# A change to a kernel

A Trainium2 kernel in raw Bass. Each change is traced through the code before it is run; then its result is given, and at the end why.

## The inputs

The reference program's inputs, by name, type and shape:

~~~text
L0_attn_x: float32 [8, 256, 128]
L0_attn_Wq: float32 [128, 128]
L0_attn_Wk: float32 [128, 128]
L0_attn_Wv: float32 [128, 128]
L0_attn_Wo: float32 [128, 128]
L0_attn_lq1: float32 [8]
L0_attn_lk1: float32 [8]
L0_attn_lq2: float32 [8]
L0_attn_lk2: float32 [8]
L0_ffn_Wr: float32 [128, 8]
L0_ffn_br: float32 [8]
L0_ffn_W1: float32 [8, 128, 512]
L0_ffn_b1: float32 [8, 512]
L0_ffn_g1: float32 [8, 512]
L0_ffn_be1: float32 [8, 512]
L0_ffn_W2: float32 [8, 512, 128]
L0_ffn_b2: float32 [8, 128]
L0_ffn_g2: float32 [8, 128]
L0_ffn_be2: float32 [8, 128]
~~~

## The kernel

This version passes the check below. Parts that the changes do not touch are left out, as marked.

~~~python
from contextlib import ExitStack
import math
import concourse.bass as bass
from concourse import mybir
F32 = mybir.dt.float32
BF16 = mybir.dt.bfloat16
I32 = mybir.dt.int32
U32 = mybir.dt.uint32
ALU = mybir.AluOpType
ACT = mybir.ActivationFunctionType
X = mybir.AxisListType.X
P = 128
BATCH, SEQ, DIM = 8, 256, 128
TOK = BATCH * SEQ
TT = TOK // P
NE, TOPK, FF = 8, 2, 512
FC = FF // P
SLOT_TILES = TOPK * TOK // P + NE - 1
EPS = 1e-5
BIG = 3.0e38
HEADS, HD, SUB = 8, 8, 16
VD = DIM // HEADS
# ... lines 23 to 29 stand in the diff
    def __call__(self, ins):
        ins.then_inc(self.sem, 1)
        self.n += 1
        self.eng.wait_ge(self.sem, self.n)
class LoopSteps:
    def __init__(self, eng, sem):
        self.eng, self.sem, self.base, self.n = eng, sem, 0, 0
    def start(self, base):
        self.base, self.n = base, 0
    def __call__(self, ins):
        ins.then_inc(self.sem, 1)
        self.n += 1
        self.eng.wait_ge(self.sem, self.base + self.n)
def build(nc, x, Wq, Wk, Wv, Wo, lq1, lk1, lq2, lk2, Wr, br, W1, b1, g1, be1, W2, b2, g2, be2, out, stages=("f1", "at", "f2")):
    with ExitStack() as ctx:
        def sb(name, shape, dt=F32):
            return ctx.enter_context(nc.sbuf_tensor(name, shape, dt))
        def sem(name):
            return ctx.enter_context(nc.semaphore(name))
        bank = [ctx.enter_context(nc.psum_tensor(f"bank{i}", [P, 512], F32)) for i in range(3)]
        quad = ctx.enter_context(nc.psum_tensor("quad", [P, 4, 512], F32))
        bank += [quad[:, i, :] for i in range(4)]
        bank.append(ctx.enter_context(nc.psum_tensor("bank7", [P, 512], F32)))
        xn_dram = nc.dram_tensor("xn_scratch", [TOK, DIM], F32).ap()
        y_dram = nc.dram_tensor("y_scratch", [SLOT_TILES * P, DIM], F32).ap()
        xs = sb("xs", [P, TT, DIM])
        xn = sb("xn", [P, TT, DIM])
# ... lines 57 to 70 left out
        ident = sb("ident", [P, P])
# ... lines 72 to 74 left out
        before = sb("before", [P, P], BF16)
# ... lines 76 to 93 left out
        gate = sb("gate", [P, TOPK, TT])
# ... lines 95 to 99 left out
        tri = sb("tri", [P, NE, NE])
        rank = sb("rank", [P, TT, NE])
        posf = sb("posf", [P, TOPK * TT])
        posi = sb("posi", [P, TOPK * TT], I32)
# ... lines 104 to 110 stand in the diff
        slot_t = sb("slot_t", [P, 40])
        slot_u = sb("slot_u", [P, 40], U32)
        ecmp = sb("ecmp", [1, 40, NE])
        eidf = sb("eidf", [1, 40])
# ... lines 115 to 124 left out
        st2 = sb("st2", [P, 2, 6])
        mv2 = sb("mv2", [P, 2, 2])
        sd2 = sb("sd2", [P, 2, 1])
# ... lines 128 to 134 stand in the diff
        s_ld_w1 = sem("s_ld_w1")
        s_bc = sem("s_bc")
        s_ld_a = sem("s_ld_a")
# ... lines 138 to 151 left out
        ident16 = sb("ident16", [P, P], BF16)
        mask_q = sb("mask_q", [P, P], BF16)
        mask_k = sb("mask_k", [P, P], BF16)
        neg_half = sb("neg_half", [P, 32])
        wrow = sb("wrow", [P, 4, DIM])
        wqkvo = sb("wqkvo", [P, 4, DIM])
# ... lines 158 to 161 left out
        neg_lam = sb("neg_lam", [P, 1])
        ast = sb("ast", [P, 2, 6])
        amv = sb("amv", [P, 2, 2])
        ave = sb("ave", [P, 2])
        ars = sb("ars", [P, 2])
        axn = sb("axn", [P, 2, DIM])
        axT = sb("axT", [P, 2 * P])
        qk = sb("qk", [P, 2, 2, DIM])
        part = sb("part", [P, 3, 2, 2 * DIM], BF16)
        q6 = sb("q6", [P, 2 * SUB, SLOTS, HD], BF16)
        k6 = sb("k6", [P, 2 * SUB, SLOTS, HD], BF16)
        vaug = sb("vaug", [P, 2, HEADS, VD + 1])
        kT = sb("kT", [P, HEADS, 2 * P], BF16)
        qT = sb("qT", [P, HEADS, 2 * P], BF16)
        qmT = sb("qmT", [P, HEADS, 2 * P], BF16)
        mx = sb("mx", [P, 2 * SUB])
        mpart = sb("mpart", [P, 3, 2 * SUB], BF16)
        prob = sb("prob", [P, 2, 2, 3 * P])
        rsum = sb("rsum", [P, 2, SUB])
        ow = sb("ow", [P, 2, SUB, VD])
        od = sb("od", [P, 2, HEADS, VD])
# ... lines 183 to 195 stand in the diff
        def moe_sync(sp, S, last):
            sp.wait_ge(S["xn"], TT)
            sp.dma_start(xn_dram.rearrange("(t p) d -> p t d", p=P), xn[:]).then_inc(S["xnst"], 16)
            def store(n, i, u):
                sp.wait_ge(S["yf"], n + 1)
                sp.dma_start(y_dram[bass.ds(n * P, P), :], yo[:, u, :]).then_inc(S[f"yst{u}"], 16)
            with sp.Fori(0, (SLOT_TILES - 1) // 2) as i:
# ... lines 203 to 210 left out
        def moe_gpsimd(pool, S):
            pool.wait_ge(S["xnst"], 16)
            pool.wait_ge(S["slot"], 1)
            def gather(n, i, u):
                pool.indirect_dma_start(out=xg[:, u, :], out_offset=None, in_=xn_dram,
                                        in_offset=bass.IndirectOffsetOnAxis(ap=slot_u[:, n:n + 1] if isinstance(n, int) else slot_u[:, bass.ds(n, 1)], axis=0)
                                        ).then_inc(S[f"xg{u}"], 16)
            def finish(n, i, u):
                e = pool.value_load(eid[0:1, bass.ds(n, 1)], min_val=0, max_val=NE - 1)
                pool.wait_ge(S["yn"], n + 1)
                if not (isinstance(n, int) and n < 2):
                    pool.wait_ge(S[f"yst{u}"], i * 16)
                pool.tensor_tensor(yo[:, u, :], yn[:, u, :], g2b[:, bass.ds(e * DIM, DIM)], ALU.mult).then_inc(S["lpool"], 1)
                pool.wait_ge(S["lpool"], n + 1)
                pool.tensor_tensor(yo[:, u, :], yo[:, u, :], be2b[:, bass.ds(e * DIM, DIM)], ALU.add).then_inc(S["yf"], 1)
            pool.wait_ge(S["eid"], 1)
            for n in range(4):
                gather(n, 0, n)
            for n in range(SLOT_TILES):
                if n + 4 < SLOT_TILES:
                    pool.wait_ge(S["xTp"], n + 1)
                    gather(n + 4, 0, n % 4)
# ... lines 233 to 248 stand in the diff
            for g in range(4):
                act.wait_ge(S["xnTp"], g + 1)
                if g:
                    act.wait_ge(S["lgp"], g)
                act.copy(xnT[:], bank[g % 2][:].rearrange("p (a b) -> p a b", a=4)).then_inc(S["xnTc"], 1)
            act.wait_ge(S["top"], 1)
            act.activation(gden[:], mw[:], ACT.Exp).then_inc(S["gexp"], 1)
            def copy_xT(m, u):
                act.wait_ge(S["xTp"], m + 1)
                if not (isinstance(m, int) and m < 2):
                    act.wait_ge(S["h"], m - 1)
                act.copy(xT[:, u, :], bank[0][:, 0:P]).then_inc(S["xTc"], 1)
            def relu(m, u):
                act.wait_ge(S["h"], m + 1)
                if not (isinstance(m, int) and m < 2):
                    act.wait_ge(S["hTp"], m - 1)
                    act.wait_ge(S["bn"], m - 1)
                act.activation(hh[:, u, :], bank[1 + u][:], ACT.Relu).then_inc(S["relu"], 1)
# ... lines 267 to 272 left out
            def body(n, u, do_x=True, do_h=True, lag=True):
                act.wait_ge(S["hTp"], n + 1)
                if not (isinstance(n, int) and n < 2):
                    act.wait_ge(S["A"], n - 1)
# ... lines 277 to 286 stand in the diff
            relu(0, 0)
            sqrt1(0, 0)
            body(0, 0, lag=False)
            body(1, 1)
            with act.Fori(1, (SLOT_TILES - 3) // 2) as i:
                for u in range(2):
                    body(i * 2 + u, u)
            for n in range(SLOT_TILES - 3, SLOT_TILES):
                body(n, n % 2, do_x=n + 2 < SLOT_TILES, do_h=n + 1 < SLOT_TILES)
            sqrt2(SLOT_TILES - 1, (SLOT_TILES - 1) % 2)
        def moe_tensor(pe, S, first):
            pe.wait_ge(s_const, NCONST)
            for g in range(4):
# ... lines 300 to 302 left out
                for j in range(4):
                    last = pe.transpose(bank[g % 2][:, j * P:(j + 1) * P], xn[:, 4 * g + j, :], ident[:])
                last.then_inc(S["xnTp"], 1)
                pe.wait_ge(S["xnTc"], g + 1)
                for j in range(4):
                    t = 4 * g + j
                    last = pe.matmul(bank[2][:, t * NE:(t + 1) * NE], xnT[:, j, :], wrs[:], start=True, stop=True)
# ... lines 310 to 318 left out
            for t in range(TT):
                last = pe.matmul(bank[4][:, 0:NE], ones16[:], picked[:, t, :], start=(t == 0), stop=(t == TT - 1))
            last.then_inc(S["rankp"], 1)
            for c in range(TOPK * TT):
                if c % 8 == 0:
                    pe.wait_ge(S["oh"], c // 8 + 1)
                last = pe.matmul(bank[5][:, 0:80], oh_lo[:, c, :], oh_hi[:, c, :, :], start=(c == 0), stop=(c == TOPK * TT - 1))
# ... lines 326 to 380 left out
        def moe_vector(dve, S, step, first):
# ... lines 382 to 397 left out
            for k in range(TOPK):
                src = lg if k == 0 else lg2
# ... lines 400 to 407 left out
            dve.tensor_tensor(mw[:], m12[:, 1, :], m12[:, 0, :], ALU.subtract).then_inc(S["top"], 1)
# ... lines 409 to 412 left out
            step(dve.tensor_tensor(tri[:], e_lt[:], ntile[:, None, :].to_broadcast([P, NE, NE]), ALU.mult))
            step(dve.tensor_reduce(start[:], tri[:], X, ALU.add))
            step(dve.tensor_tensor(end[:], start[:], ntile[:], ALU.add))
            step(dve.scalar_tensor_tensor(rank[:], start[:, None, :].to_broadcast([P, TT, NE]), float(P),
                                          bank[3][:, 0:TT * NE].rearrange("p (a b) -> p a b", b=NE), ALU.mult, ALU.add))
            for k in range(TOPK):
# ... lines 419 to 425 stand in the diff
            for q in range(4):
                c = slice(8 * q, 8 * q + 8)
                step(dve.tensor_tensor(oh_lo[:, c, :], lo_f[:, c, None].to_broadcast([P, 8, P]),
                                       lo_iota[:, None, :].to_broadcast([P, 8, P]), ALU.is_equal))
                step(dve.tensor_tensor(oh_hi[:, c, 1, :], hi_f[:, c, None].to_broadcast([P, 8, 40]),
                                       tile_iota[:, None, :].to_broadcast([P, 8, 40]), ALU.is_equal))
                step(dve.tensor_tensor(oh_hi[:, c, 0, :], oh_hi[:, c, 1, :],
                                       tcol[:, c, None].to_broadcast([P, 8, 40]), ALU.mult))
                dve.tensor_scalar(oh_hi[:, c, 1, :], oh_hi[:, c, 1, :], row_id[:], None, ALU.mult).then_inc(S["oh"], 1)
# ... lines 435 to 444 left out
            dve.tensor_tensor(gate[:, 1, :], gate[:, 0, :], gden[:], ALU.mult).then_inc(S["gate"], 1)
            if first:
                weights_vector(dve, step)
            ls = LoopSteps(dve, S["lstep"])
            PER = 4
# ... lines 450 to 497 left out
            with dve.Fori(2, (SLOT_TILES - 1) // 2) as i:
                for u in range(2):
                    body(i * 2 + u, u)
# ... lines 501 to 646 stand in the diff
            dve.wait_ge(A["lame"], 1)
# ... lines 648 to 718 stand in the diff
            step(dve.tensor_tensor(b1lo[:], b1s[:], b1hi[:, 0, :], ALU.subtract))
            step(dve.tensor_copy(b1hi[:, 1, :], b1lo[:]))
            step(dve.tensor_tensor(b1lo[:], b1lo[:], b1hi[:, 1, :], ALU.subtract))
# ... lines 722 to 728 left out
            for h in range(2):
                dve.wait_ge(s_mean, h + 1)
                for a in range(4):
                    e = 4 * h + a
                    ins = dve.tensor_tensor(w2cv[:, e], w2cv[:, e],
# ... lines 734 to 737 left out
        def weights_tensor(pe):
            pe.wait_ge(s_colc, 1)
            pe.wait_ge(s_ld_w2, 16)
            for h in range(2):
                for a in range(4):
# ... lines 743 to 747 left out
                    last = pe.matmul(o, ones[0:1, :], b2row[:, e * DIM:(e + 1) * DIM], start=False, stop=True)
            last.then_inc(s_b2m, 1)
            w2cv = w2c[:].rearrange("p (a c d) -> p a c d", a=NE, c=FC)
            for h in range(2):
                pe.wait_ge(s_w2g, h + 1)
                for c in range(FC):
                    last = pe.matmul(bank[1 + h][:].rearrange("p (a d) -> p a d", d=DIM), mean_w[:],
# ... lines 755 to 757 left out
        hold = sb("hold", [1, 2])
        gpad = sb("gpad", [1, 2])
# ... lines 760 to 779 left out
        def _(pool):
            st = Steps(pool, s_pool)
# ... lines 782 to 793 left out
            pool.iota(first_w[:], pattern=[[-1, NE]], base=NE, **io).then_inc(s_const, 1)
            pool.iota(lo_iota[:], pattern=[[1, P]], base=0, **io).then_inc(s_const, 1)
            pool.iota(tile_iota[:], pattern=[[1, 40]], base=0, **io).then_inc(s_const, 1)
            pool.iota(tcol[:], pattern=[[0, TOPK], [1, TT]], base=0, **io).then_inc(s_const, 1)
            pool.iota(row_id[:], pattern=[[0, 1]], base=0, channel_multiplier=1, allow_small_or_imprecise_dtypes=True).then_inc(s_const, 1)
            pool.wait_ge(s_const, 10)
            st(pool.tensor_copy(ident16[:], ident[:]))
            st(pool.memset(mask_q[:], 0.0))
            pool.affine_select(out=mask_k[:], in_=mask_q[:], compare_op=ALU.is_ge, fill=-BIG, base=0,
                               pattern=[[1, P]], channel_multiplier=-1).then_inc(s_const, 1)
# ... lines 804 to 809 stand in the diff
            pool.memset(k6[:, :, MAXSLOT, 0:3], 1.0).then_inc(s_const, 1)
            pool.memset(vaug[:, :, :, VD:VD + 1], 1.0).then_inc(s_const, 1)
            pool.wait_ge(s_const, 15)
            pool.dma_start(brb[:], br.rearrange("(o a) -> o a", o=1).to_broadcast([P, NE])).then_inc(s_bc, 16)
            pool.dma_start(g2b[:], g2.rearrange("(o a) d -> o (a d)", o=1).to_broadcast([P, NE * DIM])).then_inc(s_bc, 16)
            pool.dma_start(be2b[:], be2.rearrange("(o a) d -> o (a d)", o=1).to_broadcast([P, NE * DIM])).then_inc(s_bc, 16)
# ... lines 816 to 819 left out
            for h in range(2):
                pool.tensor_tensor(w2c[:].rearrange("p (a d) -> p a d", d=DIM)[:, 16 * h:16 * h + 16, :],
                                  w2s[:, 4 * h:4 * h + 4].rearrange("p a c d -> p (a c) d"),
                                  cols[:, 16 * h:16 * h + 16, None].to_broadcast([P, 16, DIM]), ALU.mult).then_inc(s_w2g, 1)
            for j, w in enumerate((lq1, lk1, lq2, lk2)):
# ... lines 825 to 832 stand in the diff
            for k in stages:
                att_scalar(act) if k == "at" else moe_scalar(act, sems[k])
        @block.tensor
        def _(pe):
            pe.wait_ge(s_ld_w, 16 * 6)
            pe.wait_ge(s_const, NCONST)
            pe.transpose(bank[6][:, 0:96], rows[:], ident[0:96, 0:96]).then_inc(s_cols, 1)
            for n, k in enumerate(stages):
                att_tensor(pe) if k == "at" else moe_tensor(pe, sems[k], n == 0)
        @block.vector
        def _(dve):
# ... lines 844 to 851 stand in the diff
STAGES = ("f1", "at", "f2")
def kernel(**inputs):
    import numpy as _np
# ... lines 855 to 867 left out
~~~

## The check

Each version is built for the chip and then run in the instruction-level simulator with its race detector on. The run must end, and the outputs must be finite and agree with the reference within bounds. A version can fail by a data race, a semaphore race, a deadlock, NaN or inf, wrong values, a read of memory that it has not written, or a refusal by the build. The simulator fills memory that was never written with NaN and refuses most reads of bytes that still belong to an earlier tile.

## Change 1, to the kernel above

~~~diff
--- before.py
+++ after.py
@@ -23,7 +23,7 @@
 SLOTS, MAXSLOT = 8, 6
 LAMBDA_INIT = 0.8 - 0.6 * math.exp(-0.3 * 6)
 GUARD = 2.0 ** 60
-ATT_STEPS = 26
+FRONT_STEPS, BACK_STEPS = 16, 7
 class Steps:
     def __init__(self, eng, sem):
         self.eng, self.sem, self.n = eng, sem, 0
@@ -104,7 +104,7 @@
         hi_i = sb("hi_i", [P, TOPK * TT], I32)
         hi_f = sb("hi_f", [P, TOPK * TT])
         lo_f = sb("lo_f", [P, TOPK * TT])
-        posu = sb("posu", [P, TOPK * TT], U32)
+        posu = sb("posu", [P, TOPK, TT + 2], U32)
         oh_lo = sb("oh_lo", [P, TOPK * TT, P], BF16)
         oh_hi = sb("oh_hi", [P, TOPK * TT, 2, 40], BF16)
         tcol = sb("tcol", [P, TOPK * TT])
@@ -128,7 +128,8 @@
         r2 = sb("r2", [P, 2, 1])
         yn = sb("yn", [P, 2, DIM])
         yo = sb("yo", [P, 2, DIM])
-        yg = sb("yg", [P, 4, TOPK, DIM])
+        yg = sb("yg", [P, 2, TOPK, DIM])
+        idx = sb("idx", [P, TOPK, 2], U32)
         s_ld_x = sem("s_ld_x")
         s_ld_w = sem("s_ld_w")
         s_ld_w2 = sem("s_ld_w2")
@@ -183,13 +184,14 @@
         osq = sb("osq", [P, 2, HEADS, VD])
         oms = sb("oms", [P, 2 * HEADS])
         orr = sb("orr", [P, 2 * HEADS])
+        vnew = sb("vnew", [P, 2, DIM])
         oT = sb("oT", [P, 2 * P])
         a_names = ("wT wTc lam lame laml var rs xn xTp xTc proj qkv clamp part kcopy qcopy kTp kTc qTp qTc s smax mparts "
-                   "qmTp qmTc st prob o on msq rms onorm oTp oTc res step").split()
+                   "qmTp qmTc st prob o on msq rms onorm oTp oTc res fstep bstep vc vaug x2").split()
         A = {n: sem(f"at_{n}") for n in a_names} if "at" in stages else {}
         names = ("x_ready mv sd rstd xn xnst xnTp xnTc lgp lg top gexp gate picked rankp pos oh slotp slot eid "
                  "xg0 xg1 xg2 xg3 xTp xTc h relu bn mv1 sq1 hTp hTa hTb A ya mv2 sq2 yn yf yst0 yst1 "
-                 "yg0 yg1 yg2 yg3 comb lstep lpool").split()
+                 "yg0 yg1 idx comb lstep lpool").split()
         sems = {k: {n: sem(f"{k}_{n}") for n in names} for k in stages if k != "at"}
         block = ctx.enter_context(nc.Block())
         NCONST = 16
@@ -233,16 +235,18 @@
                 if n:
                     finish(n - 1, (n - 1) // 2, (n - 1) % 2)
             finish(SLOT_TILES - 1, (SLOT_TILES - 1) // 2, 0)
+        def combine_gpsimd(pool, S):
             pool.wait_ge(S["yst0"], 16 * ((SLOT_TILES + 1) // 2))
             pool.wait_ge(S["yst1"], 16 * (SLOT_TILES // 2))
-            for t in range(TT):
-                if t >= 4:
-                    pool.wait_ge(S["comb"], t - 3)
-                for k in range(TOPK):
-                    c = k * TT + t
-                    pool.indirect_dma_start(out=yg[:, t % 4, k, :], out_offset=None, in_=y_dram,
-                                            in_offset=bass.IndirectOffsetOnAxis(ap=posu[:, c:c + 1], axis=0)
-                                            ).then_inc(S[f"yg{t % 4}"], 16)
+            def turn(b, waited=False):
+                if not waited:
+                    pool.wait_ge(S["idx"], b + 1)
+                for u in range(2):
+                    for k in range(TOPK):
+                        pool.indirect_dma_start(out=yg[:, u, k, :], out_offset=None, in_=y_dram,
+                                                in_offset=bass.IndirectOffsetOnAxis(ap=idx[:, k, u:u + 1], axis=0)
+                                                ).then_inc(S[f"yg{u}"], 16)
+            return turn
         def moe_scalar(act, S):
             act.wait_ge(S["mv"], TT)
             act.activation(sdev[:], mv[:, :, 1], ACT.Sqrt, bias=eps_c[:]).then_inc(S["sd"], 1)
@@ -277,10 +281,11 @@
                 act.copy(hT[:, u, 0:256], bank[3][:, 0:256]).then_inc(S["hTa"], 1)
                 if do_x:
                     copy_xT(n + 2, u)
+                if do_h:
+                    relu(n + 1, 1 - u)
                 if lag:
                     sqrt2(n - 1, 1 - u)
                 if do_h:
-                    relu(n + 1, 1 - u)
                     sqrt1(n + 1, 1 - u)
             copy_xT(0, 0)
             copy_xT(1, 1)
@@ -419,7 +424,7 @@
                 step(dve.tensor_tensor(eq[:], oh[:, k], rank[:], ALU.mult))
                 step(dve.tensor_reduce(posf[:, k * TT:(k + 1) * TT], eq[:], X, ALU.add))
             step(dve.tensor_copy(posi[:], posf[:]))
-            dve.tensor_copy(posu[:], posf[:]).then_inc(S["pos"], 1)
+            dve.tensor_copy(posu[:, :, 0:TT], posf[:].rearrange("p (k t) -> p k t", k=TOPK)).then_inc(S["pos"], 1)
             step(dve.tensor_scalar(hi_i[:], posi[:], 7, None, ALU.arith_shift_right))
             step(dve.tensor_copy(hi_f[:], hi_i[:]))
             step(dve.scalar_tensor_tensor(lo_f[:], hi_f[:], -float(P), posf[:], ALU.mult, ALU.add))
@@ -501,146 +506,182 @@
             body(SLOT_TILES - 1, 0, do_h=False)
             y_part(SLOT_TILES - 1, 0)
             y_norm(SLOT_TILES - 1, 0)
-            base = TT + PER * SLOT_TILES
-            for t in range(TT):
-                dve.wait_ge(S[f"yg{t % 4}"], 32 * (t // 4 + 1))
-                dve.scalar_tensor_tensor(xs[:, t, :], yg[:, t % 4, 0, :], gate[:, 0, t:t + 1], xs[:, t, :],
-                                         ALU.mult, ALU.add).then_inc(S["lstep"], 1)
-                dve.wait_ge(S["lstep"], base + t + 1)
-                dve.scalar_tensor_tensor(xs[:, t, :], yg[:, t % 4, 1, :], gate[:, 1, t:t + 1], xs[:, t, :],
-                                         ALU.mult, ALU.add).then_inc(S["comb"], 1)
-        def att_gpsimd(pool):
-            with pool.Fori(0, BATCH) as b:
-                pool.wait_ge(A["var"], b + 1)
-                pool.tensor_tensor(ars[:], ave[:], neg_half[:, 0:2], ALU.pow).then_inc(A["rs"], 1)
-                pool.wait_ge(A["part"], b + 1)
-                pool.tensor_tensor(gpad[:, 1:2], neg_half[0:1, 0:1], neg_half[0:1, 0:1], ALU.mult)
-                for j, at in ((0, slice(0, 4, 3)), (0, slice(5, 6)), (1, slice(1, 5, 3)), (2, slice(2, 3))):
-                    n = len(range(*at.indices(8)))
-                    last = pool.tensor_copy(k6[:, :, at, :], part[:, j, 1, :].rearrange("p (a e) -> p a e", e=HD)[:, :, None, :]
-                                            .to_broadcast([P, 2 * SUB, n, HD]))
-                last.then_inc(A["kcopy"], 1)
-                pool.wait_ge(A["msq"], b + 1)
-                pool.tensor_tensor(orr[:], oms[:], neg_half[:, 0:2 * HEADS], ALU.pow).then_inc(A["rms"], 1)
+        def combine_vector(dve, S, base):
+            def next_index(b):
+                dve.tensor_copy(idx[:], posu[:, :, bass.ds(b * 2, 2)]).then_inc(S["idx"], 1)
+            def turn(b):
+                for k in range(TOPK):
+                    for u in range(2):
+                        if k == 0:
+                            dve.wait_ge(S[f"yg{u}"], b * 32 + 32)
+                        else:
+                            dve.wait_ge(S["lstep"], b * 2 + (base + u + 1))
+                        ins = dve.scalar_tensor_tensor(
+                            xs[:, bass.ds(b * 2 + u, 1), :].rearrange("p a e -> p (a e)"), yg[:, u, k, :],
+                            gate[:, k:k + 1, bass.ds(b * 2 + u, 1)].rearrange("p a e -> p (a e)"),
+                            xs[:, bass.ds(b * 2 + u, 1), :].rearrange("p a e -> p (a e)"), ALU.mult, ALU.add)
+                        ins.then_inc(S["lstep" if k == 0 else "comb"], 1)
+                dve.wait_ge(S["comb"], b * 2 + 2)
+            return next_index, turn
+        def turns(eng, turn):
+            turn(0, True, False)
+            with eng.Fori(1, BATCH) as t:
+                turn(t, True, True)
+            turn(BATCH, False, True)
+        def att_gpsimd(pool, gather):
+            def turn(t, front, back):
+                if front:
+                    pool.wait_ge(A["var"], t + 1)
+                    pool.tensor_tensor(ars[:], ave[:], neg_half[:, 0:2], ALU.pow).then_inc(A["rs"], 1)
+                    gather(t + 1, waited=True)
+                if back:
+                    pool.wait_ge(A["msq"], t)
+                    pool.tensor_tensor(orr[:], oms[:], neg_half[:, 0:2 * HEADS], ALU.pow).then_inc(A["rms"], 1)
+            gather(0)
+            turns(pool, turn)
         def att_scalar(act):
             act.wait_ge(A["wT"], 1)
             act.copy(wqkvo[:].rearrange("p a b -> p (a b)"), bank[7][:]).then_inc(A["wTc"], 1)
             act.wait_ge(A["lam"], 1)
             act.activation(lam_e[:], lam_s[:], ACT.Exp).then_inc(A["lame"], 1)
-            with act.Fori(0, BATCH) as b:
-                act.wait_ge(A["xTp"], b + 1)
-                act.copy(axT[:], bank[0][:, 0:2 * P]).then_inc(A["xTc"], 1)
-                for u in range(2):
-                    act.wait_ge(A["proj"], b * 2 + u + 1)
-                    act.activation(qk[:, 0, u, :], bank[1][:, 0:DIM], ACT.Copy, scale=HD ** -0.5)
-                    act.copy(qk[:, 1, u, :], bank[1][:, DIM:2 * DIM])
-                    act.copy(vaug[:, u, :, 0:VD], bank[1][:, 2 * DIM:3 * DIM].rearrange("p (a e) -> p a e", e=VD)).then_inc(A["qkv"], 1)
-                for u in range(2):
-                    act.wait_ge(A["kTp"], b * 2 + u + 1)
-                    act.copy(kT[:, :, u * P:u * P + P], bank[2][:].bitcast(BF16).rearrange("p (a e) -> p a e", e=P)).then_inc(A["kTc"], 1)
-                for u in range(2):
-                    act.wait_ge(A["qmTp"], b * 2 + u + 1)
-                    act.copy(qmT[:, :, u * P:u * P + P], bank[2][:].bitcast(BF16).rearrange("p (a e) -> p a e", e=P)).then_inc(A["qmTc"], 1)
+            def turn(t, front, back):
+                c = t - 1
+                if back:
+                    for u, bk in enumerate((2, 0)):
+                        act.wait_ge(A["qmTp"], c * 2 + u + 1)
+                        act.copy(qmT[:, :, u * P:u * P + P], bank[bk][:].bitcast(BF16).rearrange("p (a e) -> p a e", e=P)).then_inc(A["qmTc"], 1)
                 for g in range(HEADS):
-                    act.wait_ge(A["st"], b * 8 + g + 1)
-                    if g >= 2:
-                        act.wait_ge(A["o"], b * 8 + g - 1)
-                    act.activation(prob[:, g % 2], quad[:, g % 2 * 2:g % 2 * 2 + 2, 0:3 * P], ACT.Exp).then_inc(A["prob"], 1)
-                act.wait_ge(A["oTp"], b + 1)
-                act.copy(oT[:], bank[1][:, 0:2 * P]).then_inc(A["oTc"], 1)
+                    if back:
+                        act.wait_ge(A["st"], c * 8 + g + 1)
+                        if g >= 2:
+                            act.wait_ge(A["o"], c * 8 + g - 1)
+                        act.activation(prob[:, g % 2], quad[:, g % 2 * 2:g % 2 * 2 + 2, 0:3 * P], ACT.Exp).then_inc(A["prob"], 1)
+                    if front and g == 1:
+                        act.wait_ge(A["xTp"], t + 1)
+                        act.copy(axT[:], bank[1][:, 0:2 * P]).then_inc(A["xTc"], 1)
+                    if front and g in (3, 4):
+                        u = g - 3
+                        act.wait_ge(A["proj"], t * 2 + u + 1)
+                        act.activation(qk[:, 0, u, :], bank[1][:, 0:DIM], ACT.Copy, scale=HD ** -0.5)
+                        act.copy(qk[:, 1, u, :], bank[1][:, DIM:2 * DIM]).then_inc(A["qkv"], 1)
+                        if u == 0:
+                            act.copy(vnew[:, 0, :], bank[1][:, 2 * DIM:3 * DIM]).then_inc(A["vc"], 1)
+                        else:
+                            act.copy(vnew[:, 1, :], bank[1][:, 2 * DIM:3 * DIM]).then_inc(A["vc"], 1)
+                if front:
+                    for u in range(2):
+                        act.wait_ge(A["kTp"], t * 2 + u + 1)
+                        act.copy(kT[:, :, u * P:u * P + P], quad[:, u, :].bitcast(BF16).rearrange("p (a e) -> p a e", e=P)).then_inc(A["kTc"], 1)
+                    for u in range(2):
+                        act.wait_ge(A["qTp"], t * 2 + u + 1)
+                        act.copy(qT[:, :, u * P:u * P + P], quad[:, 2 + u, :].bitcast(BF16).rearrange("p (a e) -> p a e", e=P)).then_inc(A["qTc"], 1)
+                if back:
+                    act.wait_ge(A["oTp"], c + 1)
+                    act.copy(oT[:], bank[1][:, 0:2 * P]).then_inc(A["oTc"], 1)
+            turns(act, turn)
         def att_tensor(pe):
             pe.wait_ge(s_ld_a, 80)
             for j in range(4):
                 last = pe.transpose(bank[7][:, j * P:(j + 1) * P], wrow[:, j, :], ident[:])
             last.then_inc(A["wT"], 1)
-            def turn8(src, u):
+            pe.wait_ge(A["wTc"], 1)
+            def turn8(src, u, dst):
                 for hp in range(HEADS):
-                    last = pe.transpose(bank[2 + 0 if src is not q6 else 2][:].bitcast(BF16)[:, hp * P:hp * P + P],
+                    last = pe.transpose(dst.bitcast(BF16)[:, hp * P:hp * P + P],
                                         src[:, u * SUB + 2 * hp:u * SUB + 2 * hp + 2].rearrange("p a s e -> p (a s e)"), ident16[:])
                 return last
-            with pe.Fori(0, BATCH) as b:
-                pe.wait_ge(A["xn"], b + 1)
-                for u in range(2):
-                    last = pe.transpose(bank[0][:, u * P:u * P + P], axn[:, u, :], ident[:])
-                last.then_inc(A["xTp"], 1)
-                pe.wait_ge(A["xTc"], b + 1)
-                for u in range(2):
+            def scores(b, n):
+                u, h0, per = (0, 8 * n, 4) if n < 2 else (1, 4 * (n - 2), 2)
+                w = (u + 1) * P
+                if n >= 2:
+                    pe.wait_ge(A["smax"], b * 6 + n - 1)
+                for a in range(per):
+                    hs = [(h, slice(64 * (h % 2), 64 * (h % 2) + MAXSLOT * HD), quad[:, n % 2 * 2 + h % 2, a * w:(a + 1) * w])
+                          for h in (h0 + 2 * a, h0 + 2 * a + 1)]
                     if u:
-                        pe.wait_ge(A["qkv"], b * 2 + 1)
-                    pe.matmul(bank[1][:, 0:3 * DIM], axT[:, u * P:u * P + P], wqkvo[:, 0:3, :], start=True, stop=True).then_inc(A["proj"], 1)
-                pe.wait_ge(A["kcopy"], b + 1)
-                for u in range(2):
-                    if u:
-                        pe.wait_ge(A["kTc"], b * 2 + 1)
-                    turn8(k6, u).then_inc(A["kTp"], 1)
-                pe.wait_ge(A["kTc"], b * 2 + 2)
-                pe.wait_ge(A["qcopy"], b + 1)
-                for u in range(2):
-                    if u:
-                        pe.wait_ge(A["qTc"], b * 2 + 1)
-                    turn8(q6, u).then_inc(A["qTp"], 1)
-                pe.wait_ge(A["qTc"], b * 2 + 2)
-                for n in range(6):
-                    u, h0, per = (0, 8 * n, 4) if n < 2 else (1, 4 * (n - 2), 2)
-                    w = (u + 1) * P
-                    if n >= 2:
-                        pe.wait_ge(A["smax"], b * 6 + n - 1)
-                    for a in range(per):
-                        hs = [(h, slice(64 * (h % 2), 64 * (h % 2) + MAXSLOT * HD), quad[:, n % 2 * 2 + h % 2, a * w:(a + 1) * w])
-                              for h in (h0 + 2 * a, h0 + 2 * a + 1)]
-                        if u:
-                            for h, r, o in hs:
-                                pe.matmul(o[:, 0:P], qT[r, h // 2, P:2 * P], kT[r, h // 2, 0:P], start=True, stop=True)
                         for h, r, o in hs:
-                            pe.matmul(o[:, w - P:w], ident16[:], mask_q[:], start=True, stop=False)
-                        for h, r, o in hs:
-                            last = pe.matmul(o[:, w - P:w], qT[r, h // 2, u * P:u * P + P], kT[r, h // 2, u * P:u * P + P],
-                                             start=False, stop=True)
-                    last.then_inc(A["s"], 1)
-                pe.wait_ge(A["mparts"], b + 1)
-                for u in range(2):
-                    if u:
-                        pe.wait_ge(A["qmTc"], b * 2 + 1)
-                    turn8(q6, u).then_inc(A["qmTp"], 1)
-                pe.wait_ge(A["qmTc"], b * 2 + 2)
-                def scores_t(g):
-                    if g >= 2:
-                        pe.wait_ge(A["prob"], b * 8 + g - 1)
-                    hs = [(slice(64 * p, 64 * p + 64), quad[:, g % 2 * 2 + p, :]) for p in range(2)]
-                    for r, o in hs:
-                        pe.matmul(o[:, P:2 * P], kT[r, g, 0:P], qmT[r, g, P:2 * P], start=True, stop=True)
-                    for r, o in hs:
-                        pe.matmul(o.rearrange("p (a e) -> p a e", e=2 * P)[:, :, 0:P], ident16[:],
-                                  mask_k[:, None, :].to_broadcast([P, 2, P]), start=True, stop=False)
-                    for r, o in hs:
-                        pe.matmul(o[:, 0:P], kT[r, g, 0:P], qmT[r, g, 0:P], start=False, stop=False)
-                    for r, o in hs:
-                        last = pe.matmul(o[:, 2 * P:3 * P], kT[r, g, P:2 * P], qmT[r, g, P:2 * P], start=False, stop=True)
-                    last.then_inc(A["st"], 1)
-                def values(g):
-                    pe.wait_ge(A["prob"], b * 8 + g + 1)
-                    v0, v1 = (vaug[:, u, g, :] for u in range(2))
-                    for p in range(2):
-                        c = slice((2 * g + p) * (VD + 1), (2 * g + p + 1) * (VD + 1))
-                        pr = prob[:, g % 2, p, :]
-                        pe.matmul(bank[7][:, c], pr[:, 0:P], v0, start=True, stop=True)
-                        pe.matmul(bank[0][:, c], pr[:, P:2 * P], v0, start=True, stop=False)
-                        last = pe.matmul(bank[0][:, c], pr[:, 2 * P:3 * P], v1, start=False, stop=True)
-                    last.then_inc(A["o"], 1)
+                            pe.matmul(o[:, 0:P], qT[r, h // 2, P:2 * P], kT[r, h // 2, 0:P], start=True, stop=True)
+                    for h, r, o in hs:
+                        pe.matmul(o[:, w - P:w], ident16[:], mask_q[:], start=True, stop=False)
+                    for h, r, o in hs:
+                        last = pe.matmul(o[:, w - P:w], qT[r, h // 2, u * P:u * P + P], kT[r, h // 2, u * P:u * P + P],
+                                         start=False, stop=True)
+                last.then_inc(A["s"], 1)
+            def scores_t(b, g):
+                if g >= 2:
+                    pe.wait_ge(A["prob"], b * 8 + g - 1)
+                hs = [(slice(64 * p, 64 * p + 64), quad[:, g % 2 * 2 + p, :]) for p in range(2)]
+                for r, o in hs:
+                    pe.matmul(o[:, P:2 * P], kT[r, g, 0:P], qmT[r, g, P:2 * P], start=True, stop=True)
+                for r, o in hs:
+                    pe.matmul(o.rearrange("p (a e) -> p a e", e=2 * P)[:, :, 0:P], ident16[:],
+                              mask_k[:, None, :].to_broadcast([P, 2, P]), start=True, stop=False)
+                for r, o in hs:
+                    pe.matmul(o[:, 0:P], kT[r, g, 0:P], qmT[r, g, 0:P], start=False, stop=False)
+                for r, o in hs:
+                    last = pe.matmul(o[:, 2 * P:3 * P], kT[r, g, P:2 * P], qmT[r, g, P:2 * P], start=False, stop=True)
+                last.then_inc(A["st"], 1)
+            def values(b, g):
+                pe.wait_ge(A["prob"], b * 8 + g + 1)
+                v0, v1 = (vaug[:, u, g, :] for u in range(2))
+                for p in range(2):
+                    c = slice((2 * g + p) * (VD + 1), (2 * g + p + 1) * (VD + 1))
+                    pr = prob[:, g % 2, p, :]
+                    pe.matmul(bank[7][:, c], pr[:, 0:P], v0, start=True, stop=True)
+                    pe.matmul(bank[0][:, c], pr[:, P:2 * P], v0, start=True, stop=False)
+                    last = pe.matmul(bank[0][:, c], pr[:, 2 * P:3 * P], v1, start=False, stop=True)
+                last.then_inc(A["o"], 1)
+            def turn(t, front, back):
+                c = t - 1
+                if back:
+                    pe.wait_ge(A["mparts"], c + 1)
+                    turn8(q6, 0, bank[2][:]).then_inc(A["qmTp"], 1)
+                    turn8(q6, 1, bank[0][:]).then_inc(A["qmTp"], 1)
+                    pe.wait_ge(A["qmTc"], c * 2 + 2)
+                    pe.wait_ge(A["vaug"], c + 1)
                 for g in range(HEADS + 1):
-                    if g < HEADS:
-                        scores_t(g)
-                    if g:
-                        values(g - 1)
-                pe.wait_ge(A["onorm"], b + 1)
-                for u in range(2):
-                    last = pe.transpose(bank[1][:, u * P:u * P + P], od[:, u].rearrange("p a e -> p (a e)"), ident[:])
-                last.then_inc(A["oTp"], 1)
-                pe.wait_ge(A["oTc"], b + 1)
-                for u in range(2):
-                    last = pe.matmul(bank[1][:, (2 + u) * P:(3 + u) * P], oT[:, u * P:u * P + P], wqkvo[:, 3, :], start=True, stop=True)
-                last.then_inc(A["res"], 1)
-        def att_vector(dve, step):
+                    if back and g < HEADS:
+                        scores_t(c, g)
+                    if back and g:
+                        values(c, g - 1)
+                    if front and g == 0:
+                        pe.wait_ge(A["xn"], t + 1)
+                        for u in range(2):
+                            last = pe.transpose(bank[1][:, u * P:u * P + P], axn[:, u, :], ident[:])
+                        last.then_inc(A["xTp"], 1)
+                    if front and g in (2, 3):
+                        u = g - 2
+                        if u == 0:
+                            pe.wait_ge(A["xTc"], t + 1)
+                        else:
+                            pe.wait_ge(A["vc"], t * 2 + 1)
+                        pe.matmul(bank[1][:, 0:3 * DIM], axT[:, u * P:u * P + P], wqkvo[:, 0:3, :], start=True, stop=True).then_inc(A["proj"], 1)
+                if front:
+                    pe.wait_ge(A["kcopy"], t + 1)
+                    for u in range(2):
+                        turn8(k6, u, quad[:, u, :]).then_inc(A["kTp"], 1)
+                    for u in range(2):
+                        turn8(q6, u, quad[:, 2 + u, :]).then_inc(A["qTp"], 1)
+                    pe.wait_ge(A["qTc"], t * 2 + 2)
+                    for n in range(3):
+                        scores(t, n)
+                if back:
+                    pe.wait_ge(A["onorm"], c + 1)
+                    for u in range(2):
+                        last = pe.transpose(bank[1][:, u * P:u * P + P], od[:, u].rearrange("p a e -> p (a e)"), ident[:])
+                    last.then_inc(A["oTp"], 1)
+                if front:
+                    scores(t, 3)
+                    scores(t, 4)
+                if back:
+                    pe.wait_ge(A["oTc"], c + 1)
+                    for u in range(2):
+                        last = pe.matmul(bank[1][:, (2 + u) * P:(3 + u) * P], oT[:, u * P:u * P + P], wqkvo[:, 3, :], start=True, stop=True)
+                    last.then_inc(A["res"], 1)
+                if front:
+                    scores(t, 5)
+            turns(pe, turn)
+        def att_vector(dve, step, next_index, combine):
             dve.wait_ge(s_ld_a, 80)
             step(dve.tensor_tensor(lam_p[:], lam_in[:, 0:4:2, :], lam_in[:, 1:4:2, :], ALU.mult))
             dve.tensor_reduce(lam_s[:], lam_p[:], X, ALU.add).then_inc(A["lam"], 1)
@@ -648,71 +689,112 @@
             step(dve.tensor_tensor(neg_lam[:], lam_e[:, 1:2], lam_e[:, 0:1], ALU.subtract))
             step(dve.tensor_scalar(neg_lam[:], neg_lam[:], -LAMBDA_INIT, None, ALU.add))
             dve.wait_ge(A["wTc"], 1)
-            ls = LoopSteps(dve, A["step"])
-            with dve.Fori(0, BATCH) as b:
-                ls.start(b * ATT_STEPS)
+            fs, bs = LoopSteps(dve, A["fstep"]), LoopSteps(dve, A["bstep"])
+            def norm(b):
                 for u in range(2):
-                    ls(dve.bn_stats(ast[:, u, :], xs[:, bass.ds(b * 2 + u, 1), :]))
-                    dve.memset(hold[:, u:u + 1], 0.0)
-                    dve.bn_aggr(amv[:, u, :], ast[:, u, :]).then_inc(A["step"], 1)
-                    ls.n += 1
-                dve.wait_ge(A["step"], ls.base + ls.n)
+                    dve.bn_stats(ast[:, u, :], xs[:, bass.ds(b * 2 + u, 1), :]).then_inc(A["fstep"], 1)
+                    fs.n += 1
+                dve.wait_ge(A["fstep"], fs.base + fs.n)
+                dve.memset(hold[:, 0:1], 0.0)
+                for u in range(2):
+                    dve.bn_aggr(amv[:, u, :], ast[:, u, :]).then_inc(A["fstep"], 1)
+                    fs.n += 1
+                dve.wait_ge(A["fstep"], fs.base + fs.n)
                 dve.tensor_scalar(ave[:], amv[:, :, 1], EPS, None, ALU.add).then_inc(A["var"], 1)
                 dve.wait_ge(A["rs"], b + 1)
                 for u in range(2):
                     last = dve.tensor_scalar(axn[:, u, :], xs[:, bass.ds(b * 2 + u, 1), :].rearrange("p a e -> p (a e)"),
                                              amv[:, u, 0:1], ars[:, u:u + 1], ALU.subtract, ALU.mult)
                 last.then_inc(A["xn"], 1)
+            def split(b, back):
                 dve.wait_ge(A["qkv"], b * 2 + 2)
                 qk2 = qk[:].rearrange("p a u e -> p a (u e)")
-                ls(dve.tensor_scalar(qk2, qk2, GUARD, -GUARD, ALU.min, ALU.max))
-                ls(dve.tensor_copy(part[:, 0], qk2))
-                ls(dve.tensor_tensor(qk2, qk2, part[:, 0], ALU.subtract))
-                ls(dve.tensor_copy(part[:, 1], qk2))
-                ls(dve.tensor_tensor(qk2, qk2, part[:, 1], ALU.subtract))
-                dve.tensor_copy(part[:, 2], qk2).then_inc(A["part"], 1)
-                dve.wait_ge(A["part"], b + 1)
-                for j, lo, n in ((0, 0, 3), (1, 3, 2), (2, 5, 1)):
-                    last = dve.tensor_copy(q6[:, :, lo:lo + n, :], part[:, j, 0, :].rearrange("p (a e) -> p a e", e=HD)[:, :, None, :]
+                fs(dve.tensor_scalar(qk2, qk2, GUARD, -GUARD, ALU.min, ALU.max))
+                for j in range(3):
+                    fs(dve.tensor_copy(part[:, j], qk2))
+                    if j < 2:
+                        fs(dve.tensor_tensor(qk2, qk2, part[:, j], ALU.subtract))
+                for dst, a, j, at in ((k6, 1, 0, slice(0, 4, 3)), (k6, 1, 0, slice(5, 6)), (k6, 1, 1, slice(1, 5, 3)), (k6, 1, 2, slice(2, 3)),
+                                      (q6, 0, 0, slice(0, 3)), (q6, 0, 1, slice(3, 5)), (q6, 0, 2, slice(5, 6))):
+                    n = len(range(*at.indices(SLOTS)))
+                    last = dve.tensor_copy(dst[:, :, at, :], part[:, j, a, :].rearrange("p (a e) -> p a e", e=HD)[:, :, None, :]
                                            .to_broadcast([P, 2 * SUB, n, HD]))
-                last.then_inc(A["qcopy"], 1)
+                last.then_inc(A["kcopy"], 1)
+            def row_max(b, n):
+                u, h0, per = (0, 8 * n, 4) if n < 2 else (1, 4 * (n - 2), 2)
+                dve.wait_ge(A["s"], b * 6 + n + 1)
+                c = u * SUB + h0
+                dve.tensor_reduce(mx[:, c:c + 2 * per].rearrange("p (a q) -> p q a", q=2),
+                                  quad[:, n % 2 * 2:n % 2 * 2 + 2, :].rearrange("p q (a e) -> p q a e", a=per), X, ALU.max
+                                  ).then_inc(A["smax"], 1)
+            def max_parts(b):
+                dve.wait_ge(A["smax"], b * 6 + 6)
+                fs(dve.tensor_scalar(mx[:], mx[:], -1.0, None, ALU.mult))
+                for j in range(3):
+                    fs(dve.tensor_copy(mpart[:, j, :], mx[:]))
+                    if j < 2:
+                        fs(dve.tensor_tensor(mx[:], mx[:], mpart[:, j, :], ALU.subtract))
+                dve.tensor_copy(q6[:, :, MAXSLOT, 0:3], mpart[:].rearrange("p j a -> p a j")).then_inc(A["mparts"], 1)
+            def outputs(c):
+                dve.wait_ge(A["o"], c * 8 + 8)
+                obs = [bank[7 if u == 0 else 0][:, 0:SUB * (VD + 1)].rearrange("p (a e) -> p a e", e=VD + 1) for u in range(2)]
                 for u in range(2):
-                    dve.wait_ge(A["qTp"], b * 2 + u + 1)
-                    dve.tensor_copy(qT[:, :, u * P:u * P + P], bank[2][:].bitcast(BF16).rearrange("p (a e) -> p a e", e=P)).then_inc(A["qTc"], 1)
-                for n in range(6):
-                    u, h0, per = (0, 8 * n, 4) if n < 2 else (1, 4 * (n - 2), 2)
-                    dve.wait_ge(A["s"], b * 6 + n + 1)
-                    c = u * SUB + h0
-                    dve.tensor_reduce(mx[:, c:c + 2 * per].rearrange("p (a q) -> p q a", q=2),
-                                      quad[:, n % 2 * 2:n % 2 * 2 + 2, :].rearrange("p q (a e) -> p q a e", a=per), X, ALU.max
-                                      ).then_inc(A["smax"], 1)
-                dve.wait_ge(A["smax"], b * 6 + 6)
-                ls(dve.tensor_scalar(mx[:], mx[:], -1.0, None, ALU.mult))
-                for j in range(3):
-                    ls(dve.tensor_copy(mpart[:, j, :], mx[:]))
-                    if j < 2:
-                        ls(dve.tensor_tensor(mx[:], mx[:], mpart[:, j, :], ALU.subtract))
-                dve.tensor_copy(q6[:, :, MAXSLOT, 0:3], mpart[:].rearrange("p j a -> p a j")).then_inc(A["mparts"], 1)
-                dve.wait_ge(A["o"], b * 8 + 8)
+                    last = dve.reciprocal(rsum[:, u, :], obs[u][:, :, VD])
+                bs(last)
+                bs(dve.tensor_scalar(rsum[:, :, 1:SUB:2], rsum[:, :, 1:SUB:2], neg_lam[:], None, ALU.mult))
                 for u in range(2):
-                    ob = bank[7 if u == 0 else 0][:, 0:SUB * (VD + 1)].rearrange("p (a e) -> p a e", e=VD + 1)
-                    ls(dve.reciprocal(rsum[:, u, :], ob[:, :, VD]))
-                    ls(dve.tensor_scalar(rsum[:, u, 1:SUB:2], rsum[:, u, 1:SUB:2], neg_lam[:], None, ALU.mult))
-                    ls(dve.tensor_tensor(ow[:, u], ob[:, :, 0:VD], rsum[:, u, :, None].to_broadcast([P, SUB, VD]), ALU.mult))
+                    last = dve.tensor_tensor(ow[:, u], obs[u][:, :, 0:VD], rsum[:, u, :, None].to_broadcast([P, SUB, VD]), ALU.mult)
+                bs(last)
                 owv = ow[:].rearrange("p u a e -> p (u a) e")
-                odv = od[:].rearrange("p u a e -> p (u a) e")
-                ls(dve.tensor_tensor(odv, owv[:, 0:2 * SUB:2, :], owv[:, 1:2 * SUB:2, :], ALU.add))
-                osv = osq[:].rearrange("p u a e -> p (u a) e")
-                ls(dve.tensor_tensor(osv, odv, odv, ALU.mult))
-                ls(dve.tensor_reduce(oms[:], osv, X, ALU.add))
+                bs(dve.tensor_tensor(odv, owv[:, 0:2 * SUB:2, :], owv[:, 1:2 * SUB:2, :], ALU.add))
+                bs(dve.tensor_tensor(osv, odv, odv, ALU.mult))
+                bs(dve.tensor_reduce(oms[:], osv, X, ALU.add))
                 dve.tensor_scalar(oms[:], oms[:], 1.0 / VD, EPS, ALU.mult, ALU.add).then_inc(A["msq"], 1)
-                dve.wait_ge(A["rms"], b + 1)
-                ls(dve.tensor_scalar(orr[:], orr[:], 1.0 - LAMBDA_INIT, None, ALU.mult))
+            odv = od[:].rearrange("p u a e -> p (u a) e")
+            osv = osq[:].rearrange("p u a e -> p (u a) e")
+            def rms(c):
+                dve.wait_ge(A["rms"], c + 1)
+                bs(dve.tensor_scalar(orr[:], orr[:], 1.0 - LAMBDA_INIT, None, ALU.mult))
                 dve.tensor_tensor(odv, odv, orr[:, :, None].to_broadcast([P, 2 * HEADS, VD]), ALU.mult).then_inc(A["onorm"], 1)
-                dve.wait_ge(A["res"], b + 1)
-                ls(dve.tensor_tensor(xs[:, bass.ds(b * 2, 2), :], xs[:, bass.ds(b * 2, 2), :],
-                                     bank[1][:, 2 * P:4 * P].rearrange("p (a e) -> p a e", e=DIM), ALU.add))
-                assert ls.n == ATT_STEPS, ls.n
+            def residual(c):
+                dve.wait_ge(A["res"], c + 1)
+                x2 = xs[:, bass.ds(c * 2, 2), :]
+                dve.tensor_tensor(x2, x2, bank[1][:, 2 * P:4 * P].rearrange("p (a e) -> p a e", e=DIM), ALU.add).then_inc(A["x2"], 1)
+            def turn(t, front, back):
+                c = t - 1
+                fs.start(t * FRONT_STEPS)
+                bs.start(c * BACK_STEPS)
+                if front:
+                    combine(t)
+                    next_index(t + 1)
+                    norm(t)
+                    split(t, back)
+                if back:
+                    outputs(c)
+                if front:
+                    dve.wait_ge(A["vc"], t * 2 + 2)
+                    dve.tensor_copy(vaug[:, :, :, 0:VD], vnew[:].rearrange("p u (a e) -> p u a e", e=VD)).then_inc(A["vaug"], 1)
+                    row_max(t, 0)
+                    row_max(t, 1)
+                if back:
+                    rms(c)
+                if front:
+                    row_max(t, 2)
+                    row_max(t, 3)
+                    row_max(t, 4)
+                if back:
+                    residual(c)
+                if front:
+                    row_max(t, 5)
+                    max_parts(t)
+                    assert fs.n == FRONT_STEPS, fs.n
+                if back:
+                    assert bs.n == BACK_STEPS, bs.n
+            next_index(0)
+            turns(dve, turn)
+            dve.wait_ge(A["x2"], BATCH)
+            for u in range(2):
+                dve.wait_ge(sems["f1"][f"yg{u}"], 32 * (BATCH + 1))
         def weights_vector(dve, step):
             dve.wait_ge(s_ld_w, 16 * 6)
             step(dve.tensor_copy(b1hi[:, 0, :], b1s[:]))
@@ -804,6 +886,7 @@
             pool.wait_ge(s_const, 11)
             pool.affine_select(out=mask_q[:], in_=mask_q[:], compare_op=ALU.is_ge, fill=-BIG, base=0,
                                pattern=[[-1, P]], channel_multiplier=1).then_inc(s_const, 1)
+            st(pool.memset(posu[:], 0))
             pool.memset(neg_half[:], -0.5).then_inc(s_const, 1)
             st(pool.memset(q6[:].bitcast(F32), 0.0))
             st(pool.memset(k6[:].bitcast(F32), 0.0))
@@ -825,8 +908,12 @@
                 pool.dma_start(lam_in[:, j, :], w.rearrange("(o a) -> o a", o=1).to_broadcast([P, HD])).then_inc(s_lam, 16)
             pool.wait_ge(s_lam, 64)
             pool.memset(gpad[:, 0:1], 0.0).then_inc(s_ld_a, 16)
-            for k in stages:
-                att_gpsimd(pool) if k == "at" else moe_gpsimd(pool, sems[k])
+            moe_gpsimd(pool, sems["f1"])
+            att_gpsimd(pool, combine_gpsimd(pool, sems["f1"]))
+            moe_gpsimd(pool, sems["f2"])
+            gather = combine_gpsimd(pool, sems["f2"])
+            for b in range(BATCH):
+                gather(b)
         @block.scalar
         def _(act):
             act.wait_ge(s_const, NCONST)
@@ -844,8 +931,14 @@
             step = Steps(dve, s_dve)
             dve.wait_ge(s_cols, 1)
             dve.tensor_copy(cols[:], bank[6][:, 0:96]).then_inc(s_colc, 1)
-            for n, k in enumerate(stages):
-                att_vector(dve, step) if k == "at" else moe_vector(dve, sems[k], step, n == 0)
+            base = TT + 4 * SLOT_TILES
+            moe_vector(dve, sems["f1"], step, True)
+            att_vector(dve, step, *combine_vector(dve, sems["f1"], base))
+            moe_vector(dve, sems["f2"], step, False)
+            next_index, combine = combine_vector(dve, sems["f2"], base)
+            for b in range(BATCH):
+                next_index(b)
+                combine(b)
 _INS = ['L0_attn_x', 'L0_attn_Wq', 'L0_attn_Wk', 'L0_attn_Wv', 'L0_attn_Wo', 'L0_attn_lq1', 'L0_attn_lk1',
         'L0_attn_lq2', 'L0_attn_lk2', 'L0_ffn_Wr', 'L0_ffn_br', 'L0_ffn_W1', 'L0_ffn_b1', 'L0_ffn_g1',
         'L0_ffn_be1', 'L0_ffn_W2', 'L0_ffn_b2', 'L0_ffn_g2', 'L0_ffn_be2']
~~~

### Trace

1. Hunks in order.
- Constants: `ATT_STEPS` becomes `FRONT_STEPS, BACK_STEPS = 16, 7`.
- Buffers: `posu` becomes [P,2,18]; `yg` is halved to two slots; `idx` [P,2,2] and `vnew` [P,2,128] are new.
- Semaphores: `fstep bstep vc vaug x2` and `idx` are added; `step`, `yg2` and `yg3` go.
- The pool combine moves to `combine_gpsimd`. In the MoE, `relu` moves before `sqrt2`. The `posu` write is sliced.
- DVE combine becomes `combine_vector`. Attention is pipelined through `turns`: front of batch t with back of c = t-1. Banks 0, 1, 2, quad and 7 are reassigned.
- Pool zeroes `posu`. The drivers interleave the f1 combine with attention.

2. Space and names. `yg` shrinks by 2048 bytes per partition and `vnew` adds 1024, so the total falls. `posu` gains 16 bytes and `idx` 16. The printed semaphore lists grow by a net of two, and the Trainium skill (its overview) gives the 256 on the core, of which some are reserved.

3. Who writes the `posu` pad columns 16 and 17? `st(pool.memset(posu[:], 0))` runs and is waited for before the later `s_const` increments. PE waits for `NCONST` before the rank work that DVE's `posu[:, :, 0:TT]` depends on. `next_index` reaches b=8, columns 16:18, inside 18 and zero. Gather 8 then reads row 0 of `y_dram`, which is in bounds and stored.

4. Gather counts. `gather(0)` waits `yst0`, `yst1`, then `idx >= 1`. Turns 0..7 issue gathers 1..8, so each `yg{u}` reaches 9*32 = 288. `combine(0)` waits 32, `combine(3)` 128, `combine(7)` 256. The final wait is 32*(8+1) = 288, so gather 8 finishes before DVE starts f2 and can let new `y_dram` stores go. Both DMAs of a slot share one semaphore, but only the full 32 is awaited and the next pair starts after it.

5. Can `idx` or `yg` be overwritten early? `next_index(t+1)` follows `combine(t)`, whose `yg` waits prove gather t complete. Pool skips the `idx` wait inside attention, but waits `A["var"] >= t+1`. That increment is on a DVE instruction after the index copy, and the bn steps wait in between; the PSUM page calls the VectorE queue strict FIFO. `combine(t)` ends with `wait_ge(S["comb"], b * 2 + 2)`, so `yg` has been read before gather t+1. For f2, gather b waits `idx >= b+1`, which gives the same order.

6. Combine arithmetic. `base = TT + 4 * SLOT_TILES` matches `PER = 4`. At b=3, k=0 brings `lstep` to base+8; k=1 waits base+7 and base+8, and each is met by its own u. `comb` goes to 7 and 8 in tile order, as before. `gate[:, k:k+1, ds]` flattens to [P,1].

7. Step counts. Front: norm 4, split 1+3+2 = 6, max_parts 6, total 16. Back: outputs 6 and rms 1, total 7. At t=0 `bs.start(-7)` is never used. Both asserts hold.

8. PE/ACT front at t=0. PE waits `xn` 1, writes bank 1, and ACT at g=1 copies `axT`. PE g=2 waits `xTc` 1 and projects. ACT g=3 copies q, k, then `vnew` with `vc` 1. PE g=3 waits `vc` 1 before overwriting bank 1, so all three reads are over. DVE waits `qkv` 2, writes `part`, `k6` and `q6`, and posts `kcopy`; the `qcopy` wait is replaced since the last copy carries one increment for both.

9. Middle turn, t=3, c=2. PE waits `mparts` 3 and transposes q6 to banks 2 and 0. DVE read bank 0 in `outputs(1)`, before that `mparts`. PE waits `qmTc` 6 before values write bank 0. `vaug >= 3` was posted in turn 2. ACT g=3 needs `st` 20 and `o` 18; PE issues scores_t(3) before its `vc` 7 wait, so there is no cycle. `split(3)` overwrites q6 only after `qkv` 8, which follows PE's q6 transposes. The stale slot 6 of q6 is excluded from scores by `MAXSLOT*HD` = 48 rows.

10. Quad reuse. `values(c,7)` waits `prob` 24, so every Exp read is over before k6 and q6 transposes fill banks quad 0..3. PE waits `qTc` 8 before `scores(3,0)`. ACT's kT copies precede its qT copies. Scores 2..5 wait `smax` 19, 20, 21, 22, one above each preceding user of the pair. `row_max` reads all 512 columns, which 4*128 or 2*256 fill.

11. Is there a wait cycle in the tail? PE: scores 0..2, `onorm`, oTp, scores 3 and 4, `oTc`, res, scores 5. DVE: outputs, vaug, row_max 0 and 1, rms, row_max 2..4, residual, row_max 5. rms needs pool, whose `msq >= t` comes from outputs and whose gather was already issued. row_max 2 needs only scores 2, which PE issues before its `onorm` wait. ACT reaches `oTp` after its qT copies. Every wait has an earlier producer.

12. Bank 1 and `vaug` in the tail. oTp follows `onorm`, and rms follows DVE's `vc >= 2t+2`, so ACT has finished reading the projection. Residual reads columns 256:512 after `res`, and the next `xn` comes later in DVE order. `vaug` is rewritten only after `o >= 8c+8`; its ones column stays from pool. `od` is rewritten after `res` of the earlier batch. `vnew` is rewritten only after the following `xn`, hence after DVE's copy.

13. Last turn, t=8, back only. It consumes the mparts, qmT and `vaug` of batch 7. Residual brings `x2` to 8, and DVE waits for that before f2 reads `xs`.

14. The MoE swap: relu(n+1) needs `h` n+2, `hTp` n and `bn` n, while sqrt2(n-1) feeds y_norm(n-1). Could h(n+1) depend on sqrt2(n-1)? Gather n+1 is issued in pool iteration n-3, before finish(n-1), so the pool path closes. The PE and DVE body order is left out; nothing printed makes the cycle.

15. No fault follows from the printed lines. The riskiest access is pool's unwaited read of `idx`, closed by `pool.wait_ge(A["var"], t + 1)` behind the index copy in DVE order. The remaining doubt is the hidden MoE body order. The forecast is a pass.

Verdict before the run: it passes the check (chance of passing: 80 in 100).

### Result

The version passed the check.

## Why change 1 passed

A near version failed with a data race:

~~~text
RaceCondition: Single-core race (core 0)
READ(xs) without proper synchronization with prior op WRITE(xs) which is DVE instruction #1008, but this READ is only synchronized with DVE instructions through #1007.
Prior Instruction I-6247 : DVE TensorTensor wait:S[at_res]>=8 out=[dt.float32@xs_set+1792:[[2048, 128], [1, 256]]] in=[dt.float32@xs_set+1792:[[2048, 128], [1, 256]], dt.float32@bank1_set+256:[[512, 128], [1, 256]]] op=AluOpType.add  update:S[at_x2]++1
Current Instruction I-6264 : DVE BNStats out=[dt.float32@stats_set+84:[[96, 128], [1, 6]]] in=[dt.float32@xs_set+1792:[[2048, 128], [1, 128]]]  update:S[f2_lstep]++1
~~~

From that version to this one:

~~~diff
--- before.py
+++ after.py
@@ -793,4 +793,5 @@
             next_index(0)
             turns(dve, turn)
+            dve.wait_ge(A["x2"], BATCH)
             for u in range(2):
                 dve.wait_ge(sems["f1"][f"yg{u}"], 32 * (BATCH + 1))
~~~

The easiest place to break is the hand-over of `xs` from attention to f2. `residual` adds batch c into `x2 = xs[:, bass.ds(c * 2, 2), :]` and only increments `A["x2"]`. Before the change the same add went through `ls(...)`, which waited on it at once.

Inside the pipelined loop this is harmless. `combine(t)` and `norm(t)` touch tiles 2t and 2t+1, while the residual touches 2t-2 and 2t-1. After `turn(BATCH, False, True)`, f2 reads every tile again. `dve.wait_ge(A["x2"], BATCH)` holds DVE until all eight adds are complete.

The near version lacks exactly that line. Its message names I-6247, the add after `at_res>=8`, writing from `xs_set+1792`, which is 14*128, so tiles 14 and 15. It is paired with I-6264, f2's BNStats at the same offset. The read was synchronized with DVE only through #1007, and the write is #1008. The remaining wait on `yg{u}` covers gathers, not a DVE write.

The rule comes from the message and from the Trainium skill's VectorE page: queue order and DRAIN do not make a same-engine read-after-write safe. That page also measured that one intervening DVE op removed the stale read. Whether the near version would read stale data on a chip is not run.

The trace in hindsight. The forecast was right. Step 13 decided it: "Residual brings `x2` to 8, and DVE waits for that before f2 reads `xs`". Step 15 ranked the unwaited `idx` read as riskier; its ordering argument also holds, but the near run shows the exposed place was the `x2` wait.

One phrase is false. Step 1 says "Banks 0, 1, 2, quad and 7 are reassigned"; bank 7 keeps the `wT` transposes and `bank[7][:, c]` for the values, before and after.

Step 14 leans on left-out MoE body lines. The pass settles its doubt about a wait cycle there for the simulator, along with the pad gather of step 3.

To carry over. When pipelining a loop turns a stepped DVE write into one that only increments a semaphore, find the first later DVE read of the same bytes, including in the stage after the loop, and check that a wait covers the last turn's write.
